# A change to a kernel

A Trainium2 kernel in raw Bass. Each change is traced through the code before it is run; then its result is given, and at the end why.

## The inputs

From the reference program:

~~~python
kernel_name = 'mk_seq_postln_d1_jaxref_r4_a4c088'
~~~

The reference program's inputs, by name, type and shape:

~~~text
L0_attn_hidden_states: float32 [2, 2048, 256]
L0_attn_w_qkv: float32 [1024, 256]
L0_attn_w_gated: float32 [512, 256]
L0_attn_w_proj: float32 [256, 512]
L0_attn_decay: float32 [8]
L0_ffn_w_gate: float32 [704, 256]
L0_ffn_w_up: float32 [704, 256]
L0_ffn_w_down: float32 [256, 704]
~~~

## The kernel

This version passes the check below. Parts that the changes do not touch are left out, as marked.

~~~python
from contextlib import ExitStack
import numpy as np
import concourse.bass as bass
from concourse import mybir
from concourse.alu_op_type import AluOpType as ALU
F32 = mybir.dt.float32
BF16 = mybir.dt.bfloat16
F32R = mybir.dt.float32r
U32 = mybir.dt.uint32
I32 = mybir.dt.int32
ACT = mybir.ActivationFunctionType
AX = mybir.AxisListType
P = 128
BATCH, SEQ, DM = 2, 2048, 256
QK, VD, HEADS = 256, 512, 8
DQ, DV = QK // HEADS, VD // HEADS
FF = 704
BLOCK = 16
KC = DM // P
CHUNKS = SEQ // P
TILES = BATCH * CHUNKS
PAIRS = QK // 2
GROUPS = 2
PER = HEADS // GROUPS
WIN = 2 * QK + 2 * VD
BANK = 512
GU = 2 * FF
GU_TILES = GU // P
VC = VD // P
FC = -(-FF // P)
F_AT = [min(P * c, FF - P) for c in range(FC)]
F_OLD = FC * P - FF
EPS = 1e-5
FP4_MAX, SCALE_MIN = 6.0, 1e-12
TIE_DOWN = 1.0 + 2.0 ** -22
EXPONENT = 0x7F800000
ROUNDER_BY, ROUNDER_FROM = 0.75 * 2.0 ** 22, 1.125 * 2.0 ** 22
FP4_STEPS = 5
RSQRT_GUESS = 0x5F3759DF
POW_STEPS = 2 + P.bit_length() - 1
POW_PITCH = 264
LOOP_FROM, LOOP_TO = 3, TILES // 2 - 1
PIECES = 2 * (LOOP_TO - LOOP_FROM)
W4 = GU_TILES * DM + KC * FF
PIECE = W4 // PIECES
assert PIECE * PIECES == W4 and PIECE % BLOCK == 0
NORMS = HEADS + 1
ZEROED = 7
NORM_STEPS = 14
def slot(h):
    return 2 * (h % PER) + h // PER
def retention_ffn(nc, x_tok, x_feat, w_in, w_proj, w_gu, w_down, decay, tables, eye, pow_dram, out):
    with ExitStack() as ctx:
        def sb(name, shape, dt=F32):
            return ctx.enter_context(nc.sbuf_tensor(name, shape, dt))
        def psum(name, shape):
            return ctx.enter_context(nc.psum_tensor(name, shape, F32))
        def sem(name):
            return ctx.enter_context(nc.semaphore(name))
        proj = psum("proj", [P, 3, BANK])
        turn = psum("turn", [P, BANK])
        score = psum("score", [P, 2, BANK])
        mixed = psum("mixed", [P, BANK])
        upd_y = psum("upd_y", [P, GROUPS * DV + DM])
        upd = upd_y[:, 0:GROUPS * DV].rearrange("p (g v) -> p g v", v=DV)
        y = upd_y[:, GROUPS * DV:]
        ident = sb("ident", [P, P])
        win_hi = sb("win_hi", [P, KC, WIN], F32R)
        win_lo = sb("win_lo", [P, KC, WIN], F32R)
        w4 = sb("w4", [P, W4])
        wgu_hi = sb("wgu_hi", [P, KC, GU], F32R)
        wgu_lo = sb("wgu_lo", [P, KC, GU], F32R)
        wdown = sb("wdown", [P, FC, DM])
        powers = sb("powers", [HEADS, POW_PITCH])
        dcol = sb("dcol", [HEADS, 1])
        dq = sb("dq", [P, GROUPS, P])
        inv_count = sb("inv_count", [P, NORMS])
        shared = sb("shared", [P, 8 * HEADS * P])
        def views(buffer, *shapes):
            parts, at = [], 0
            for shape in shapes:
                size = int(np.prod(shape))
                axes = "abc"[:len(shape)]
                dims = dict(zip(axes, shape))
                flat = buffer[:, at:at + size]
                parts.append(flat if len(shape) == 1 else flat.rearrange(f"p ({' '.join(axes)}) -> p {' '.join(axes)}", **dims))
                at += size
            return parts
        rot, vs, gate, gated, state_bd, ret, dmask, wproj = views(
            shared, (2, 2 * QK), (2, VD), (2, VD), (2, VD), (2, GROUPS, PER * DV), (HEADS, P), (HEADS, P), (VC, DM))
# ... lines 91 to 113 left out
        gatedT = sb("gatedT", [P, VC, P])
        resid = sb("resid", [P, 2, DM])
        x1 = sb("x1", [P, TILES, DM])
        def quantiser(name, cols, bufs, unit=None, rounder=None):
            unit = sb(name + "_unit", [P, bufs, cols]) if unit is None else unit
            rounder = sb(name + "_rounder", [P, bufs, cols]) if rounder is None else rounder
            return {"amax": sb(name + "_amax", [P, cols // BLOCK]), "inv": sb(name + "_inv", [P, cols // BLOCK]),
                    "scale": sb(name + "_scale", [P, bufs, cols // BLOCK]),
                    "unit": unit,
                    "rounder": rounder,
                    "step": sem(name + "_step"), "rounder_ready": sem(name + "_rounder_ready"),
                    "rounded": sem(name + "_rounded"), "ready": sem(name + "_ready"), "bufs": bufs}
        w_fp4 = quantiser("w", PIECE, 1)
        x_fp4 = quantiser("x", DM, 2)
        x_steps = sb("x_steps", [P, TILES, DM], BF16)
        x_scales = sb("x_scales", [P, TILES, DM // BLOCK])
        silu, h, h_unit, h_rounder, hq, hT, resid2, y_out = views(
            shared, (FF,), (FF,), (2, FF), (2, FF), (2, FF), (FC, P), (2, DM), (2, DM))
        h_fp4 = quantiser("h", FF, 2, h_unit, h_rounder)
        xq = sb("xq", [P, 2, DM])
        xq_hi = sb("xq_hi", [P, 2, KC, P], F32R)
        xq_lo = sb("xq_lo", [P, 2, KC, P], F32R)
        stats2 = sb("stats2", [P, 2, 6])
        pair = {k: sb(k + "2", [P, 2]) for k in ("msum", "mdif", "m2", "mean", "var", "rstd", "rsq", "shift")}
        ld_const, ld_proj, ld_w4, ld_decay = (sem(s) for s in ("ld_const", "ld_proj", "ld_w4", "ld_decay"))
        ld_win = [sem(f"ld_win{j}") for j in range(WIN // BANK)]
        pow_saved, ld_mask = sem("pow_saved"), sem("ld_mask")
        ld_xf = [sem("ld_xf0"), sem("ld_xf1")]
        ld_xt = [sem("ld_xt0"), sem("ld_xt1")]
        ld_tab = sem("ld_tab")
        stored = [sem("stored0"), sem("stored1")]
        zeroed = sem("zeroed")
        win_hi_ready, win_lo_ready = sem("win_hi_ready"), sem("win_lo_ready")
        pow_step = sem("pow_step")
# ... lines 148 to 152 left out
        scores_done, ret_ready = sem("scores_done"), sem("ret_ready")
        qd_ready, kd_ready = sem("qd_ready"), sem("kd_ready")
        out_done, upd_done = sem("out_done"), sem("upd_done")
        state_scaled, state_summed, state_placed = sem("state_scaled"), sem("state_summed"), sem("state_placed")
        head_stats_done, resid_stats_done = sem("head_stats_done"), sem("resid_stats_done")
        joint_step = sem("joint_step")
        heads_ready, normed_done, gated_ready = sem("heads_ready"), sem("normed_done"), sem("gated_ready")
        gated_turned, gatedT_ready, y_done = sem("gated_turned"), sem("gatedT_ready"), sem("y_done")
        resid_done, x1_ready = sem("resid_done"), sem("x1_ready")
        w_turned, w_hi_ready, w_lo_ready, wd_ready = sem("w_turned"), sem("w_hi_ready"), sem("w_lo_ready"), sem("wd_ready")
        xT_done, xq_hi_ready, xq_lo_ready = sem("xT_done"), sem("xq_hi_ready"), sem("xq_lo_ready")
        gu_done = [sem(f"gu{j}_done") for j in range(3)]
        silu_done = [sem("silu0_done"), sem("silu1_done")]
        h_done = [sem("h0_done"), sem("h1_done")]
        hT_done, hT_ready, z_done = sem("hT_done"), sem("hT_ready"), sem("z_done")
        resid2_done, stats2_done, pair_step = sem("resid2_done"), sem("stats2_done"), sem("pair_step")
        pair_ready, out_ready, xq_ready = sem("pair_ready"), sem("out_ready"), sem("xq_ready")
        xt_dram = x_tok.rearrange("b (c p) k -> c b p k", p=P)
        xf_dram = x_feat.rearrange("b (k p) (c t) -> c b p k t", p=P, t=P)
        tab_dram = tables.rearrange("(c p) f w j -> c p f w j", p=P)
        out_dram = out.rearrange("b (c p) k -> c b p k", p=P)
        w4_gu = w4[:, 0:GU_TILES * DM].rearrange("p (r k) -> p r k", k=DM)
        w4_down = w4[:, GU_TILES * DM:W4].rearrange("p (r k) -> p r k", k=FF)
        GU_COLS = [(BANK * j, min(BANK, GU - BANK * j)) for j in range(3)]
        G1 = FF - BANK
        U1 = BANK - G1
        GU_GROUPS = [(c, r, min(4, GU_TILES - r)) for c in range(KC) for r in range(0, GU_TILES, 4)]
        W_GROUPS = len(GU_GROUPS) + FC // 2
        W_FIRST = 3
        head_cols = lambda t: t.rearrange("p (h v) -> p h v", v=DV)
        over_blocks = lambda t: t.rearrange("p (b e) -> p b e", e=BLOCK)
        spread = lambda t: t.unsqueeze(2).to_broadcast([P, t.shape[1], BLOCK])
        def need(eng, s, value):
            if not (isinstance(value, int) and value <= 0):
                eng.wait_ge(s, value)
        def both_loops(eng, body, ffn_body, turn_weights=None):
            first, last = 2 * LOOP_FROM, 2 * LOOP_TO
            for n in range(-2, first):
                body(n, n % 2, None)
            with eng.Fori(LOOP_FROM, LOOP_TO) as i:
                for b in range(2):
                    body(2 * i + b, b, 2 * i + b - first)
            ffn_at = -2
            for n in range(last, TILES + 4):
                body(n, n % 2, None)
                if turn_weights is not None and n < TILES:
                    for group in range(W_FIRST) if n < TILES - 1 else range(W_FIRST, W_GROUPS):
                        turn_weights(group)
                while n >= TILES - 1 and ffn_at < n - TILES + 1:
                    ffn_body(ffn_at, ffn_at % 2)
                    ffn_at += 1
            for n in range(ffn_at, first):
                ffn_body(n, n % 2)
            with eng.Fori(LOOP_FROM, LOOP_TO) as i:
                for b in range(2):
                    ffn_body(2 * i + b, b)
            for n in range(last, TILES + 4):
                ffn_body(n, n % 2)
        def valid(n):
            return not isinstance(n, int) or 0 <= n < TILES
        def loads(n, b):
            return 16 * ((n - b) // 2 + 1) if isinstance(n, int) else 8 * (n - b) + 16
        block = ctx.enter_context(nc.Block())
        @block.sync
        def _(sp):
            def load_xf(c, b):
                n = 2 * c + b
                need(sp, x_hi_ready, n - 1)
                need(sp, x_lo_ready, n - 1)
                sp.dma_start(xf[:, b], xf_dram[c, b]).then_inc(ld_xf[b], 16)
            def load_xt(c, b):
                need(sp, resid_done, 2 * c + b - 1)
                sp.dma_start(xt[:, b], xt_dram[c, b]).then_inc(ld_xt[b], 16)
            def load_tab(c):
                need(sp, cos_done, 2 * c)
                need(sp, sin_done, 2 * c)
                sp.dma_start(tab[:], tab_dram[c]).then_inc(ld_tab, 16)
            load_xf(0, 0)
            sp.dma_start(dcol[:], decay.rearrange("(h a) -> h a", a=1)).then_inc(ld_decay, 16)
            load_xf(0, 1)
            load_tab(0)
            sp.dma_start(ident[:], eye).then_inc(ld_const, 16)
            sp.wait_ge(pow_step, POW_STEPS)
            sp.dma_start(pow_dram, powers[:].unsqueeze(1).to_broadcast([HEADS, P, POW_PITCH])).then_inc(pow_saved, 16)
            load_xf(1, 0)
            load_xf(1, 1)
            sp.wait_ge(pow_saved, 16)
            for g in range(GROUPS):
                src = bass.AP(tensor=pow_dram.tensor, offset=g * PER * P * POW_PITCH + P,
                             ap=[[POW_PITCH - 1, P], [P * POW_PITCH, PER], [1, P]])
                sp.dma_start(dmask[:].rearrange("p (j g) t -> p j g t", g=GROUPS)[:, :, g, :], src).then_inc(ld_mask, 16)
            for j in range(PER):
                src = bass.AP(tensor=pow_dram.tensor, offset=j * P * POW_PITCH + P + 1,
                             ap=[[0, DQ], [PER * P * POW_PITCH, GROUPS], [1, P]])
                sp.dma_start(dq[DQ * j:DQ * (j + 1)], src).then_inc(ld_mask, 16)
            for b in range(2):
                load_xt(0, b)
            sp.dma_start(wproj[:], w_proj.rearrange("(c p) n -> p c n", p=P)).then_inc(ld_proj, 16)
            sp.dma_start(w4_gu, w_gu.rearrange("(r p) k -> p r k", p=P)).then_inc(ld_w4, 16)
            sp.dma_start(w4_down, w_down.rearrange("(r p) k -> p r k", p=P)).then_inc(ld_w4, 16)
            load_tab(1)
            with sp.Fori(1, CHUNKS - 1) as c:
                load_xf(c + 1, 0)
                load_xf(c + 1, 1)
                load_xt(c, 0)
                load_tab(c + 1)
                load_xt(c, 1)
            for b in range(2):
                load_xt(CHUNKS - 1, b)
            def store(c, b):
                sp.wait_ge(out_ready, 2 * c + b + 1)
                sp.dma_start(out_dram[c, b], y_out[:, b]).then_inc(stored[b], 16)
            with sp.Fori(0, CHUNKS) as c:
                for b in range(2):
                    store(c, b)
            for b in range(2):
                sp.wait_ge(stored[b], 16 * CHUNKS)
        @block.scalar
        def _(act):
# ... lines 272 to 275 left out
            def split_x(n, b):
                act.wait_ge(ld_xf[b], loads(n, b))
                need(act, g_done, n - 1)
                act.activation(x_hi[:, b], xf[:, b], ACT.Copy).then_inc(x_hi_ready, 1)
            def copy_gatedT(n):
                act.wait_ge(gated_turned, n + 1)
                act.activation(gatedT[:].rearrange("p c t -> p (c t)"), turn[:], ACT.Copy).then_inc(gatedT_ready, 1)
            def copy_qk(n):
                act.wait_ge(qk_done, n + 1)
                need(act, cos_done, n)
                need(act, sin_done, n)
                act.activation(qk[:].rearrange("p a b j -> p (a b j)"), proj[:, 0], ACT.Copy).then_inc(qk_copied, 1)
            def make_rounder(q, n, b):
                act.wait_ge(q["step"], FP4_STEPS * (n + 1))
                act.activation(q["rounder"][:, b], q["rounder"][:, b], ACT.Copy, bias=ROUNDER_FROM, scale=ROUNDER_BY).then_inc(q["rounder_ready"], 1)
            def copy_qkT(n):
                act.wait_ge(turned, n + 1)
                need(act, scores_done, n)
                need(act, qd_ready, n)
                act.activation(qkT[:].rearrange("p c t -> p (c t)"), turn[:], ACT.Copy).then_inc(qkT_ready, 1)
            def copy_v(n, b):
                act.wait_ge(v_done, n + 1)
                need(act, upd_done, n - 1)
                act.activation(vs[:, b], proj[:, 1], ACT.Copy).then_inc(v_copied, 1)
            def open_gate(n, b):
                act.wait_ge(g_done, n + 1)
                need(act, gated_ready, n - 1)
                act.activation(gate[:, b], proj[:, 2], ACT.Silu).then_inc(gate_ready, 1)
            def normalise_heads(n):
                act.wait_ge(heads_ready, n + 1)
# ... lines 306 to 338 left out
            split_x(0, 0)
            for j in range(WIN // BANK):
                cols = slice(BANK * j, BANK * (j + 1))
                act.wait_ge(ld_win[j], 16)
                act.activation(win_hi[:, :, cols], raw[:, :, cols], ACT.Copy).then_inc(win_hi_ready, 1)
            split_x(1, 1)
            def turn_weights(group):
                act.wait_ge(w_turned, group + 1)
                if group < len(GU_GROUPS):
                    c, r, m = GU_GROUPS[group]
                    act.activation(wgu_hi[:, c, P * r:P * (r + m)], proj[:, group % 3, 0:P * m], ACT.Copy).then_inc(w_hi_ready, 1)
                    return
                c = 2 * (group - len(GU_GROUPS))
                src = proj[:, group % 3].rearrange("p (c n) -> p c n", n=DM)
                if c + 2 < FC:
                    act.activation(wdown[:, c:c + 2], src, ACT.Copy).then_inc(wd_ready, 1)
                else:
                    act.activation(wdown[:, c], src[:, 0], ACT.Copy)
                    act.activation(wdown[F_OLD:P, c + 1], src[F_OLD:P, 1], ACT.Copy).then_inc(wd_ready, 1)
            def split_xq(n, b):
                act.wait_ge(xT_done, n + 1)
                need(act, gu_done[2], n - 1)
                act.activation(xq_hi[:, b].rearrange("p c t -> p (c t)"), turn[:, 0:DM], ACT.Copy).then_inc(xq_hi_ready, 1)
            def open_ffn(n, part):
                act.wait_ge(gu_done[part], n + 1)
                need(act, h_done[1], n)
                cols = (0, BANK) if part == 0 else (BANK, FF)
                act.activation(silu[:, cols[0]:cols[1]], proj[:, part, 0:cols[1] - cols[0]], ACT.Silu).then_inc(silu_done[part], 1)
            def copy_hT(n):
                act.wait_ge(hT_done, n + 1)
                need(act, z_done, n)
                act.activation(hT[:, 0:4].rearrange("p c t -> p (c t)"), score[:, 0], ACT.Copy)
                act.activation(hT[:, 4:FC].rearrange("p c t -> p (c t)"), score[:, 1, 0:(FC - 4) * P], ACT.Copy).then_inc(hT_ready, 1)
            def norm_out(n, b):
                act.wait_ge(pair_ready, n + 2 - b)
                need(act, stored[b], loads(n, b) - 16)
                act.activation(y_out[:, b], resid2[:, b], ACT.Identity, bias=pair["shift"][:, b:b + 1], scale=pair["rstd"][:, b:b + 1]).then_inc(out_ready, 1)
            def ffn_body(n, b):
                if valid(n):
                    open_ffn(n, 0)
                if valid(n + 1):
                    split_xq(n + 1, 1 - b)
                if valid(n - 3):
                    copy_hT(n - 3)
                if valid(n - 1):
                    make_rounder(h_fp4, n - 1, 1 - b)
                if valid(n):
                    open_ffn(n, 1)
                if valid(n - 4) and b == 1:
                    norm_out(n - 5, 0)
                    norm_out(n - 4, 1)
            both_loops(act, body, ffn_body, turn_weights)
        @block.vector
        def _(dve):
            dve.memset(powers[:], 0.0).then_inc(zeroed, 1)
            dve.memset(state[:], 0.0).then_inc(zeroed, 1)
            dve.memset(state_bd[:], 0.0).then_inc(zeroed, 1)
            dve.memset(wdown[0:F_OLD, FC - 1], 0.0).then_inc(zeroed, 1)
            dve.memset(stats[:], 1.0).then_inc(zeroed, 1)
            dve.memset(inv_count[:, 0:HEADS], 1.0 / DV).then_inc(zeroed, 1)
            dve.memset(inv_count[:, HEADS:NORMS], 1.0 / DM).then_inc(zeroed, 1)
            dve.wait_ge(zeroed, ZEROED)
            dve.memset(powers[:, P:P + 1], 1.0).then_inc(pow_step, 1)
            dve.wait_ge(ld_decay, 16)
            dve.tensor_copy(powers[:, P + 1:P + 2], dcol[:]).then_inc(pow_step, 1)
            m, steps = 1, 2
            while m < P:
# ... lines 406 to 410 left out
            def rotate_cos(n, b):
                dve.wait_ge(qk_copied, n + 1)
                dve.wait_ge(ld_tab, loads(n, b))
                need(dve, rot_ready, n)
                dve.tensor_tensor(qk_cos[:], qk[:], tab[:, 0].unsqueeze(2).to_broadcast([P, 2, 2, PAIRS]), ALU.mult).then_inc(cos_done, 1)
            def rotate_sum(n, b):
# ... lines 417 to 422 left out
                dve.tensor_tensor(half[:, :, :, 0], part(qk_cos, 0), part(qk_sin, 1), ALU.subtract)
                dve.tensor_tensor(half[:, :, :, 1], part(qk_cos, 1), part(qk_sin, 0), ALU.add).then_inc(rot_ready, 1)
            def decay_scores(n):
                dve.wait_ge(scores_done, n + 1)
# ... lines 427 to 431 left out
            def add_resid(n, b):
                dve.wait_ge(y_done, n + 1)
                dve.wait_ge(ld_xt[b], loads(n, b))
                need(dve, x1_ready, n - 1)
                dve.tensor_tensor(resid[:, b], y, xt[:, b], ALU.add).then_inc(resid_done, 1)
            def resid_stats(n, b):
                dve.wait_ge(resid_done, n + 1)
                dve.bn_stats(stats[:, HEADS], resid[:, b]).then_inc(resid_stats_done, 1)
            def head_stats(n):
                dve.wait_ge(out_done, n + 1)
                for k in range(HEADS):
                    last = dve.bn_stats(stats[:, k], mixed[:, DV * k:DV * (k + 1)])
                last.then_inc(head_stats_done, 1)
            def sum_state(n, b):
                dve.wait_ge(upd_done, n + 1)
                dve.wait_ge(state_scaled, n + 1)
                need(dve, state_placed, n - 1)
                dve.tensor_tensor(state[:, b], state_s[:], upd, ALU.add).then_inc(state_summed, 1)
            def mean_sums(st, t, step):
                dve.tensor_tensor(t["msum"][:], st[:, :, 1], st[:, :, 4], ALU.add)
                dve.tensor_tensor(t["mdif"][:], st[:, :, 1], st[:, :, 4], ALU.subtract)
                dve.tensor_tensor(t["m2"][:], st[:, :, 2], st[:, :, 5], ALU.add).then_inc(step, 1)
            def mean_parts(counts, t, step, done):
                dve.wait_ge(step, done + 1)
                dve.tensor_scalar(t["mean"][:], t["msum"][:], 0.5, None, ALU.mult)
                dve.scalar_tensor_tensor(t["rsq"][:], t["mdif"][:], 0.25, t["mdif"][:], ALU.mult, ALU.mult)
                dve.tensor_tensor(t["m2"][:], t["m2"][:], counts, ALU.mult).then_inc(step, 1)
            def variance(t, step, done):
                dve.wait_ge(step, done + 2)
                dve.scalar_tensor_tensor(t["var"][:], t["rsq"][:], EPS, t["m2"][:], ALU.add, ALU.add).then_inc(step, 1)
            def guess_shift(t, step, done):
                dve.wait_ge(step, done + 3)
                dve.tensor_scalar(t["rstd"][:].bitcast(U32), t["var"][:].bitcast(U32), 1, None, ALU.logical_shift_right).then_inc(step, 1)
            def guess(t, step, done):
                dve.wait_ge(step, done + 4)
                dve.tensor_scalar(t["rstd"][:].bitcast(I32), t["rstd"][:].bitcast(I32), -1.0, float(RSQRT_GUESS), ALU.mult, ALU.add).then_inc(step, 1)
            def newton_square(k, t, step, done):
                dve.wait_ge(step, done + 3 * k + 5)
                dve.tensor_tensor(t["rsq"][:], t["rstd"][:], t["rstd"][:], ALU.mult).then_inc(step, 1)
            def newton_product(k, t, step, done):
                dve.wait_ge(step, done + 3 * k + 6)
                dve.scalar_tensor_tensor(t["rsq"][:], t["rsq"][:], -0.5, t["var"][:], ALU.mult, ALU.mult).then_inc(step, 1)
            def newton_update(k, t, step, done):
                dve.wait_ge(step, done + 3 * k + 7)
                dve.scalar_tensor_tensor(t["rstd"][:], t["rsq"][:], 1.5, t["rstd"][:], ALU.add, ALU.mult).then_inc(step, 1)
            def newton(k, t, step, done):
                newton_square(k, t, step, done)
                newton_product(k, t, step, done)
                newton_update(k, t, step, done)
# ... lines 481 to 488 left out
            def shift_heads(n):
                dve.wait_ge(joint_step, NORM_STEPS * (n + 1))
                dve.scalar_tensor_tensor(shift[:], mean[:, 0:HEADS], -1.0, rstd[:, 0:HEADS], ALU.mult, ALU.mult).then_inc(heads_ready, 1)
            def norm_x1(n, b):
                dve.wait_ge(joint_step, NORM_STEPS * (n + 3))
                dve.tensor_scalar(x1[:, n], resid[:, b], mean[:, HEADS:NORMS], rstd[:, HEADS:NORMS],
                                  ALU.subtract, ALU.mult).then_inc(x1_ready, 1)
            def block_max(q, src, n):
                dve.tensor_reduce(q["amax"][:], over_blocks(src), AX.X, ALU.max, apply_absolute_value=True).then_inc(q["step"], 1)
            def block_scale(q, n, scale):
                need(dve, q["ready"], n + 1 - q["bufs"])
                dve.wait_ge(q["step"], FP4_STEPS * n + 1)
                dve.tensor_scalar(scale, q["amax"][:], 1.0 / FP4_MAX, SCALE_MIN, ALU.mult, ALU.max)
                dve.tensor_scalar(q["inv"][:], q["amax"][:], TIE_DOWN / FP4_MAX, SCALE_MIN * TIE_DOWN, ALU.mult, ALU.max).then_inc(q["step"], 1)
            def block_inverse(q, n):
                dve.wait_ge(q["step"], FP4_STEPS * n + 2)
                dve.reciprocal(q["inv"][:], q["inv"][:]).then_inc(q["step"], 1)
            def block_unit(q, src, n, b):
                dve.wait_ge(q["step"], FP4_STEPS * n + 3)
                dve.tensor_tensor(over_blocks(q["unit"][:, b]), over_blocks(src), spread(q["inv"][:]), ALU.mult).then_inc(q["step"], 1)
            def block_exponent(q, n, b):
                dve.wait_ge(q["step"], FP4_STEPS * n + 4)
                dve.tensor_scalar(q["rounder"][:, b].bitcast(U32), q["unit"][:, b].bitcast(U32), EXPONENT, None, ALU.bitwise_and).then_inc(q["step"], 1)
            def body(n, b, piece):
# ... lines 513 to 554 left out
                if valid(n - 3):
                    block_max(x_fp4, x1[:, n - 3], n - 3)
                if isinstance(n, int) and n == 2 * LOOP_FROM - 1:
                    dve.wait_ge(ld_w4, 32)
                if piece is not None:
                    src = w4[:, bass.ds(piece * PIECE, PIECE)]
                    block_max(w_fp4, src, piece)
                    block_scale(w_fp4, piece, w_fp4["scale"][:, 0])
                    block_inverse(w_fp4, piece)
                    block_unit(w_fp4, src, piece, 0)
                    block_exponent(w_fp4, piece, 0)
            for j in range(WIN // BANK):
                cols = slice(BANK * j, BANK * (j + 1))
                dve.wait_ge(win_hi_ready, j + 1)
                dve.tensor_tensor(win_lo[:, :, cols], raw[:, :, cols], win_hi[:, :, cols].bitcast(F32), ALU.subtract).then_inc(win_lo_ready, 1)
            def turn_weights(group):
                if group < len(GU_GROUPS):
                    c, r, m = GU_GROUPS[group]
                    cols = slice(P * r, P * (r + m))
                    dve.wait_ge(w_hi_ready, group + 1)
                    dve.tensor_tensor(wgu_lo[:, c, cols], proj[:, group % 3, 0:P * m], wgu_hi[:, c, cols].bitcast(F32),
                                      ALU.subtract).then_inc(w_lo_ready, 1)
            def add_out(n, b):
                dve.wait_ge(z_done, n + 1)
                if isinstance(n, int) and n == 0:
                    dve.wait_ge(x1_ready, TILES)
                need(dve, out_ready, n - 1)
                dve.tensor_tensor(resid2[:, b], mixed[:, 0:DM], x1[:, n], ALU.add).then_inc(resid2_done, 1)
            def out_stats(n, b):
                dve.wait_ge(resid2_done, n + 1)
                dve.bn_stats(stats2[:, b], resid2[:, b]).then_inc(stats2_done, 1)
            def pair_step_of(n):
                return pair, pair_step, NORM_STEPS // 2 * (n - 1)
            def pair_mean(n):
                dve.wait_ge(stats2_done, n + 1)
                need(dve, out_ready, n - 1)
                mean_sums(stats2, pair, pair_step)
                mean_parts(inv_count[:, HEADS:NORMS].to_broadcast([P, 2]), *pair_step_of(n))
                variance(*pair_step_of(n))
            def pair_guess(n):
                guess_shift(*pair_step_of(n))
                guess(*pair_step_of(n))
            def pair_shift(n):
                dve.wait_ge(pair_step, NORM_STEPS // 2 * (n + 1))
                dve.scalar_tensor_tensor(pair["shift"][:], pair["mean"][:], -1.0, pair["rstd"][:], ALU.mult, ALU.mult).then_inc(pair_ready, 2)
            def gate_up(n):
                dve.wait_ge(silu_done[1], n + 1)
                dve.wait_ge(gu_done[1], n + 1)
                need(dve, h_fp4["step"], FP4_STEPS * n)
                dve.tensor_tensor(h[:, 0:U1], proj[:, 1, G1:BANK], silu[:, 0:U1], ALU.mult).then_inc(h_done[0], 1)
                dve.wait_ge(gu_done[2], n + 1)
                dve.tensor_tensor(h[:, U1:FF], proj[:, 2, 0:FF - U1], silu[:, U1:FF], ALU.mult).then_inc(h_done[1], 1)
            def split_xq(n, b):
                dve.wait_ge(xq_hi_ready, n + 1)
                dve.tensor_tensor(xq_lo[:, b].rearrange("p c t -> p (c t)"), turn[:, 0:DM],
                                  xq_hi[:, b].rearrange("p c t -> p (c t)").bitcast(F32), ALU.subtract).then_inc(xq_lo_ready, 1)
            def ffn_body(n, b):
                norm = valid(n - 4) and b == 1
                if valid(n - 4):
                    add_out(n - 4, b)
                if valid(n - 1):
                    for done in h_done:
                        dve.wait_ge(done, n)
                    block_max(h_fp4, h[:], n - 1)
                if valid(n - 4):
                    out_stats(n - 4, b)
                if isinstance(n, int) and n == 1:
                    dve.wait_ge(gated_turned, TILES)
                if valid(n - 1):
                    block_scale(h_fp4, n - 1, h_fp4["scale"][:, 1 - b])
                if norm:
                    pair_mean(n - 4)
                if valid(n - 1):
                    block_inverse(h_fp4, n - 1)
                if norm:
                    pair_guess(n - 4)
                if valid(n - 1):
                    block_unit(h_fp4, h[:], n - 1, 1 - b)
                if norm:
                    newton(0, *pair_step_of(n - 4))
                if valid(n - 1):
                    block_exponent(h_fp4, n - 1, 1 - b)
                if norm:
                    newton(1, *pair_step_of(n - 4))
                if valid(n + 1):
                    split_xq(n + 1, 1 - b)
                if norm:
                    newton(2, *pair_step_of(n - 4))
                    pair_shift(n - 4)
                if valid(n):
                    gate_up(n)
            both_loops(dve, body, ffn_body, turn_weights)
        @block.gpsimd
        def _(pool):
            def rotate_sin(n, b):
                pool.wait_ge(qk_copied, n + 1)
                pool.wait_ge(ld_tab, loads(n, b))
                need(pool, rot_ready, n)
                for w in range(2):
                    last = pool.tensor_tensor(qk_sin[:, w], qk[:, w], tab[:, 1, w].unsqueeze(1).to_broadcast([P, 2, PAIRS]), ALU.mult)
                last.then_inc(sin_done, 1)
            def decay_k(n, b):
                pool.wait_ge(rot_ready, n + 1)
                if isinstance(n, int) and n == 0:
                    pool.wait_ge(ld_mask, 16 * (GROUPS + PER))
                need(pool, upd_done, n)
# ... lines 661 to 666 left out
            def scale_state(n, b):
                need(pool, state_summed, n)
                if isinstance(n, int) and n == 0:
                    pool.wait_ge(zeroed, ZEROED)
                pool.tensor_tensor(state_s[:], state[:, b], dq[:, :, P - 1].unsqueeze(2).to_broadcast([P, GROUPS, DV]),
                                   ALU.mult).then_inc(state_scaled, 1)
            def decay_q(n):
                pool.wait_ge(qkT_ready, n + 1)
                need(pool, out_done, n)
                pool.tensor_tensor(qdT[:], qkT[:, 0:GROUPS], dq[:], ALU.mult).then_inc(qd_ready, 1)
            def apply_gate(n, b):
                pool.wait_ge(normed_done, n + 1)
                pool.wait_ge(gate_ready, n + 1)
                need(pool, gated_turned, n - 1)
                pool.tensor_tensor(gated[:, b], normed[:], gate[:, b], ALU.mult).then_inc(gated_ready, 1)
            def round_fp4(q, n, b):
                pool.wait_ge(q["rounder_ready"], n + 1)
                pool.tensor_tensor(q["unit"][:, b], q["unit"][:, b], q["rounder"][:, b], ALU.add).then_inc(q["rounded"], 1)
                pool.wait_ge(q["rounded"], 2 * n + 1)
                pool.tensor_tensor(q["unit"][:, b], q["unit"][:, b], q["rounder"][:, b], ALU.subtract).then_inc(q["rounded"], 1)
            def rescale(q, dst, n, b):
                pool.wait_ge(q["rounded"], 2 * n + 2)
                pool.tensor_tensor(over_blocks(dst), over_blocks(q["unit"][:, b]), spread(q["scale"][:, b]), ALU.mult).then_inc(q["ready"], 1)
            def round_x1(n, b):
                pool.wait_ge(x_fp4["rounder_ready"], n + 1)
                pool.tensor_tensor(x_fp4["unit"][:, b], x_fp4["unit"][:, b], x_fp4["rounder"][:, b], ALU.add).then_inc(x_fp4["rounded"], 1)
                pool.wait_ge(x_fp4["rounded"], n + 1)
                pool.tensor_tensor(x_steps[:, n], x_fp4["unit"][:, b], x_fp4["rounder"][:, b], ALU.subtract).then_inc(x_fp4["ready"], 1)
            def split_x(n, b):
                pool.wait_ge(x_hi_ready, n + 1)
                need(pool, g_done, n - 1)
                pool.tensor_tensor(x_lo[:, b], xf[:, b], x_hi[:, b].bitcast(F32), ALU.subtract).then_inc(x_lo_ready, 1)
            def round_w4(piece):
                round_fp4(w_fp4, piece, 0)
                rescale(w_fp4, w4[:, bass.ds(piece * PIECE, PIECE)], piece, 0)
# ... lines 702 to 720 left out
            def rescale_x(n, b):
                pool.wait_ge(x_fp4["ready"], n + 1)
                need(pool, xT_done, n - 1)
                pool.tensor_tensor(over_blocks(xq[:, b]), over_blocks(x_steps[:, n]), spread(x_scales[:, n]), ALU.mult).then_inc(xq_ready, 1)
            def ffn_body(n, b):
                if valid(n + 2):
                    rescale_x(n + 2, b)
                if valid(n - 1):
                    round_fp4(h_fp4, n - 1, 1 - b)
                    need(pool, hT_done, n - 2)
                    rescale(h_fp4, hq[:, 1 - b], n - 1, 1 - b)
            both_loops(pool, body, ffn_body)
        @block.tensor
        def _(pe):
            def wide(dst, lhs_hi, lhs_lo, rhs_hi, rhs_lo, lo, width):
                parts = [(lhs_hi[:, c], r[:, c]) for c in range(KC) for r in (rhs_hi, rhs_lo)]
                parts += [(lhs_lo[:, c], rhs_hi[:, c]) for c in range(KC)]
                for k, (lhs, rhs) in enumerate(parts):
                    last = pe.matmul(dst, lhs, rhs[:, lo:lo + width], start=k == 0, stop=k == len(parts) - 1)
                return last
            def project(n, b, part, done):
                if isinstance(n, int) and n == 0:
                    pe.wait_ge(win_lo_ready, part + 1)
                wide(proj[:, part], x_hi[:, b], x_lo[:, b], win_hi, win_lo, BANK * part, BANK).then_inc(done, 1)
            def project_qk(n, b):
                pe.wait_ge(x_lo_ready, n + 1)
                need(pe, qk_copied, n)
                project(n, b, 0, qk_done)
            def project_v(n, b):
                need(pe, v_copied, n)
                project(n, b, 1, v_done)
            def project_gate(n, b):
                need(pe, gate_ready, n)
                project(n, b, 2, g_done)
            def turn_qk(n, b):
                pe.wait_ge(rot_ready, n + 1)
                need(pe, gatedT_ready, n - 1)
                for m in range(2 * GROUPS):
                    last = pe.transpose(turn[:, P * m:P * (m + 1)], rot[:, b, P * m:P * (m + 1)], ident[:])
                last.then_inc(turned, 1)
# ... lines 761 to 797 left out
            def turn_gated(n, b):
                pe.wait_ge(gated_ready, n + 1)
                if isinstance(n, int) and n >= TILES - 2:
                    pe.wait_ge(xq_lo_ready, n - TILES + 3)
                for c in range(VC):
                    last = pe.transpose(turn[:, P * c:P * (c + 1)], gated[:, b, P * c:P * (c + 1)], ident[:])
                last.then_inc(gated_turned, 1)
            def project_out(n):
# ... lines 806 to 808 left out
                need(pe, resid_done, n)
                pe.wait_ge(state_summed, n + 2 if not isinstance(n, int) else min(n + 2, TILES))
                for c in range(VC):
                    last = pe.matmul(y, gatedT[:, c], wproj[:, c], start=c == 0, stop=c == VC - 1)
# ... lines 813 to 831 left out
            pe.wait_ge(ld_const, 16)
            def turn_weights(group):
                if group == 0:
                    pe.wait_ge(w_fp4["ready"], PIECES)
                    for left in (qk_copied, v_copied, gate_ready):
                        pe.wait_ge(left, TILES)
                need(pe, w_lo_ready, group - 2)
                if group < len(GU_GROUPS):
                    c, r, count = GU_GROUPS[group]
                    for m in range(count):
                        last = pe.transpose(proj[:, group % 3, P * m:P * (m + 1)], w4_gu[:, r + m, P * c:P * (c + 1)], ident[:])
                else:
                    c = 2 * (group - len(GU_GROUPS))
                    for m in range(2):
                        for r in range(KC):
                            last = pe.transpose(proj[:, group % 3, DM * m + P * r:DM * m + P * (r + 1)],
                                                w4_down[:, r, F_AT[c + m]:F_AT[c + m] + P], ident[:])
                last.then_inc(w_turned, 1)
            def gate_up(n, b, j):
                lo, width = GU_COLS[j]
                if j == 0:
                    pe.wait_ge(xq_lo_ready, n + 1)
                    if isinstance(n, int) and n == 0:
                        pe.wait_ge(w_lo_ready, len(GU_GROUPS))
                        pe.wait_ge(wd_ready, FC // 2)
                need(pe, silu_done[0] if j == 0 else h_done[0] if j == 1 else h_done[1], n)
                wide(proj[:, j, 0:width], xq_hi[:, b], xq_lo[:, b], wgu_hi, wgu_lo, lo, width).then_inc(gu_done[j], 1)
            def turn_h(n, b):
                pe.wait_ge(h_fp4["ready"], n + 1)
                for c in range(FC):
                    last = pe.transpose(score[:, c // 4, P * (c % 4):P * (c % 4 + 1)], hq[:, b, F_AT[c]:F_AT[c] + P], ident[:])
                last.then_inc(hT_done, 1)
            def turn_xq(n, b):
                pe.wait_ge(xq_ready, n + 1)
                if isinstance(n, int) and n < 3:
                    pe.wait_ge(*((qkT_ready, TILES), (gatedT_ready, TILES - 1), (gatedT_ready, TILES))[n])
                need(pe, xq_lo_ready, n)
                for c in range(KC):
                    last = pe.transpose(turn[:, P * c:P * (c + 1)], xq[:, b, P * c:P * (c + 1)], ident[:])
                last.then_inc(xT_done, 1)
            def down(n):
                pe.wait_ge(hT_ready, n + 1)
                need(pe, resid2_done, n)
                for c in range(FC):
                    last = pe.matmul(mixed[:, 0:DM], hT[:, c], wdown[:, c], start=c == 0, stop=c == FC - 1)
                last.then_inc(z_done, 1)
            def ffn_body(n, b):
                if valid(n):
                    gate_up(n, b, 0)
                if valid(n + 1):
                    turn_xq(n + 1, 1 - b)
                if valid(n - 3):
                    turn_h(n - 3, 1 - b)
                if valid(n):
                    gate_up(n, b, 1)
                    gate_up(n, b, 2)
                if valid(n - 3):
                    down(n - 3)
            both_loops(pe, body, ffn_body, turn_weights)
def xpos_tables():
    pair = np.arange(PAIRS, dtype=np.float64)
    scale_vec = ((2.0 * pair + 0.4 * QK) / (1.4 * QK)).astype(np.float32).astype(np.float64)
    pos = np.arange(SEQ, dtype=np.float32)
    inv_freq = (1.0 / 10000.0 ** (pair / PAIRS)).astype(np.float32)
    angle = (pos[:, None] * inv_freq[None, :]).astype(np.float64)
    scale = scale_vec[None, :] ** (pos[:, None].astype(np.float64) / 512.0)
    by = (scale * DQ ** -0.5, 1.0 / scale)
    return np.stack([np.stack([f(angle) * s for s in by], 1) for f in (np.cos, np.sin)], 1).astype(np.float32)
def kernel(L0_attn_hidden_states, L0_attn_w_qkv, L0_attn_w_gated, L0_attn_w_proj, L0_attn_decay,
           L0_ffn_w_gate, L0_ffn_w_up, L0_ffn_w_down):
# ... lines 902 to 919 left out
    args = [nc.dram_tensor(f"in_{k}", v.shape, F32, kind="ExternalInput").ap() for k, v in ins.items()]
    pow_dram = nc.dram_tensor("pow_dram", (HEADS, P, POW_PITCH), F32, kind="Internal").ap()
    out = nc.dram_tensor("out", x.shape, F32, kind="ExternalOutput").ap()
# ... lines 923 to 926 left out
~~~

## The check

Each version is built for the chip and then run in the instruction-level simulator with its race detector on. The run must end, and the outputs must be finite and agree with the reference within bounds. A version can fail by a data race, a semaphore race, a deadlock, NaN or inf, wrong values, a read of memory that it has not written, or a refusal by the build. The simulator fills memory that was never written with NaN and refuses most reads of bytes that still belong to an earlier tile.

## Change 1, to the kernel above

~~~diff
--- before.py
+++ after.py
@@ -45,7 +45,7 @@
 PIECE = W4 // PIECES
 assert PIECE * PIECES == W4 and PIECE % BLOCK == 0
 NORMS = HEADS + 1
-ZEROED = 7
+ZEROED = 6
 NORM_STEPS = 14
 def slot(h):
     return 2 * (h % PER) + h // PER
@@ -70,7 +70,6 @@
         w4 = sb("w4", [P, W4])
         wgu_hi = sb("wgu_hi", [P, KC, GU], F32R)
         wgu_lo = sb("wgu_lo", [P, KC, GU], F32R)
-        wdown = sb("wdown", [P, FC, DM])
         powers = sb("powers", [HEADS, POW_PITCH])
         dcol = sb("dcol", [HEADS, 1])
         dq = sb("dq", [P, GROUPS, P])
@@ -127,8 +126,10 @@
         x_fp4 = quantiser("x", DM, 2)
         x_steps = sb("x_steps", [P, TILES, DM], BF16)
         x_scales = sb("x_scales", [P, TILES, DM // BLOCK])
-        silu, h, h_unit, h_rounder, hq, hT, resid2, y_out = views(
-            shared, (FF,), (FF,), (2, FF), (2, FF), (2, FF), (FC, P), (2, DM), (2, DM))
+        silu, h, h_unit, h_rounder, hq, resid2, y_out = views(
+            shared, (FF,), (FF,), (2, FF), (2, FF), (2, FF), (2, DM), (2, DM))
+        (hT_hi, wdown_hi), (hT_lo, wdown_lo) = (
+            views(w[:].rearrange("p c n -> p (c n)"), (2, FC * P), (FC, DM)) for w in (win_hi, win_lo))
         h_fp4 = quantiser("h", FF, 2, h_unit, h_rounder)
         xq = sb("xq", [P, 2, DM])
         xq_hi = sb("xq_hi", [P, 2, KC, P], F32R)
@@ -159,12 +160,12 @@
         heads_ready, normed_done, gated_ready = sem("heads_ready"), sem("normed_done"), sem("gated_ready")
         gated_turned, gatedT_ready, y_done = sem("gated_turned"), sem("gatedT_ready"), sem("y_done")
         resid_done, x1_ready = sem("resid_done"), sem("x1_ready")
-        w_turned, w_hi_ready, w_lo_ready, wd_ready = sem("w_turned"), sem("w_hi_ready"), sem("w_lo_ready"), sem("wd_ready")
+        w_turned, w_hi_ready, w_lo_ready = sem("w_turned"), sem("w_hi_ready"), sem("w_lo_ready")
         xT_done, xq_hi_ready, xq_lo_ready = sem("xT_done"), sem("xq_hi_ready"), sem("xq_lo_ready")
         gu_done = [sem(f"gu{j}_done") for j in range(3)]
         silu_done = [sem("silu0_done"), sem("silu1_done")]
         h_done = [sem("h0_done"), sem("h1_done")]
-        hT_done, hT_ready, z_done = sem("hT_done"), sem("hT_ready"), sem("z_done")
+        hT_done, hT_hi_ready, hT_lo_ready, z_done = sem("hT_done"), sem("hT_hi_ready"), sem("hT_lo_ready"), sem("z_done")
         resid2_done, stats2_done, pair_step = sem("resid2_done"), sem("stats2_done"), sem("pair_step")
         pair_ready, out_ready, xq_ready = sem("pair_ready"), sem("out_ready"), sem("xq_ready")
         xt_dram = x_tok.rearrange("b (c p) k -> c b p k", p=P)
@@ -206,7 +207,7 @@
             with eng.Fori(LOOP_FROM, LOOP_TO) as i:
                 for b in range(2):
                     ffn_body(2 * i + b, b)
-            for n in range(last, TILES + 4):
+            for n in range(last, TILES + 5):
                 ffn_body(n, n % 2)
         def valid(n):
             return not isinstance(n, int) or 0 <= n < TILES
@@ -349,12 +350,11 @@
                     act.activation(wgu_hi[:, c, P * r:P * (r + m)], proj[:, group % 3, 0:P * m], ACT.Copy).then_inc(w_hi_ready, 1)
                     return
                 c = 2 * (group - len(GU_GROUPS))
-                src = proj[:, group % 3].rearrange("p (c n) -> p c n", n=DM)
-                if c + 2 < FC:
-                    act.activation(wdown[:, c:c + 2], src, ACT.Copy).then_inc(wd_ready, 1)
-                else:
-                    act.activation(wdown[:, c], src[:, 0], ACT.Copy)
-                    act.activation(wdown[F_OLD:P, c + 1], src[F_OLD:P, 1], ACT.Copy).then_inc(wd_ready, 1)
+                src = proj[:, group % 3]
+                old = DM if c + 2 == FC else BANK
+                act.activation(wdown_hi[:, c:c + 2].rearrange("p c n -> p (c n)")[:, 0:old], src[:, 0:old], ACT.Copy).then_inc(w_hi_ready, 1)
+                if old < BANK:
+                    act.activation(wdown_hi[F_OLD:P, c + 1], src[F_OLD:P, old:BANK], ACT.Copy).then_inc(w_hi_ready, 1)
             def split_xq(n, b):
                 act.wait_ge(xT_done, n + 1)
                 need(act, gu_done[2], n - 1)
@@ -364,11 +364,11 @@
                 need(act, h_done[1], n)
                 cols = (0, BANK) if part == 0 else (BANK, FF)
                 act.activation(silu[:, cols[0]:cols[1]], proj[:, part, 0:cols[1] - cols[0]], ACT.Silu).then_inc(silu_done[part], 1)
-            def copy_hT(n):
+            def split_h(n, b):
                 act.wait_ge(hT_done, n + 1)
-                need(act, z_done, n)
-                act.activation(hT[:, 0:4].rearrange("p c t -> p (c t)"), score[:, 0], ACT.Copy)
-                act.activation(hT[:, 4:FC].rearrange("p c t -> p (c t)"), score[:, 1, 0:(FC - 4) * P], ACT.Copy).then_inc(hT_ready, 1)
+                need(act, z_done, n - 1)
+                act.activation(hT_hi[:, b, 0:BANK], score[:, 0], ACT.Copy)
+                act.activation(hT_hi[:, b, BANK:], score[:, 1, 0:FC * P - BANK], ACT.Copy).then_inc(hT_hi_ready, 1)
             def norm_out(n, b):
                 act.wait_ge(pair_ready, n + 2 - b)
                 need(act, stored[b], loads(n, b) - 16)
@@ -379,21 +379,20 @@
                 if valid(n + 1):
                     split_xq(n + 1, 1 - b)
                 if valid(n - 3):
-                    copy_hT(n - 3)
+                    split_h(n - 3, 1 - b)
                 if valid(n - 1):
                     make_rounder(h_fp4, n - 1, 1 - b)
                 if valid(n):
                     open_ffn(n, 1)
-                if valid(n - 4) and b == 1:
-                    norm_out(n - 5, 0)
-                    norm_out(n - 4, 1)
+                if valid(n - 5) and b == 0:
+                    norm_out(n - 6, 0)
+                    norm_out(n - 5, 1)
             both_loops(act, body, ffn_body, turn_weights)
         @block.vector
         def _(dve):
             dve.memset(powers[:], 0.0).then_inc(zeroed, 1)
             dve.memset(state[:], 0.0).then_inc(zeroed, 1)
             dve.memset(state_bd[:], 0.0).then_inc(zeroed, 1)
-            dve.memset(wdown[0:F_OLD, FC - 1], 0.0).then_inc(zeroed, 1)
             dve.memset(stats[:], 1.0).then_inc(zeroed, 1)
             dve.memset(inv_count[:, 0:HEADS], 1.0 / DV).then_inc(zeroed, 1)
             dve.memset(inv_count[:, HEADS:NORMS], 1.0 / DM).then_inc(zeroed, 1)
@@ -568,12 +567,29 @@
                 dve.wait_ge(win_hi_ready, j + 1)
                 dve.tensor_tensor(win_lo[:, :, cols], raw[:, :, cols], win_hi[:, :, cols].bitcast(F32), ALU.subtract).then_inc(win_lo_ready, 1)
             def turn_weights(group):
+                dve.wait_ge(w_hi_ready, group + 1 + (group == W_GROUPS - 1))
                 if group < len(GU_GROUPS):
                     c, r, m = GU_GROUPS[group]
                     cols = slice(P * r, P * (r + m))
-                    dve.wait_ge(w_hi_ready, group + 1)
                     dve.tensor_tensor(wgu_lo[:, c, cols], proj[:, group % 3, 0:P * m], wgu_hi[:, c, cols].bitcast(F32),
                                       ALU.subtract).then_inc(w_lo_ready, 1)
+                    return
+                c = 2 * (group - len(GU_GROUPS))
+                src = proj[:, group % 3]
+                old = DM if c + 2 == FC else BANK
+                flat = lambda t: t[:, c:c + 2].rearrange("p c n -> p (c n)")[:, 0:old]
+                last = dve.tensor_tensor(flat(wdown_lo), src[:, 0:old], flat(wdown_hi).bitcast(F32), ALU.subtract)
+                if old < BANK:
+                    dve.tensor_tensor(wdown_lo[F_OLD:P, c + 1], src[F_OLD:P, old:BANK], wdown_hi[F_OLD:P, c + 1].bitcast(F32), ALU.subtract)
+                    for part in (wdown_hi, wdown_lo):
+                        last = dve.memset(part[0:F_OLD, c + 1].bitcast(F32), 0.0)
+                last.then_inc(w_lo_ready, 1)
+            def split_h(n, b):
+                dve.wait_ge(hT_hi_ready, n + 1)
+                need(dve, z_done, n - 1)
+                dve.tensor_tensor(hT_lo[:, b, 0:BANK], score[:, 0], hT_hi[:, b, 0:BANK].bitcast(F32), ALU.subtract)
+                dve.tensor_tensor(hT_lo[:, b, BANK:], score[:, 1, 0:FC * P - BANK], hT_hi[:, b, BANK:].bitcast(F32),
+                                  ALU.subtract).then_inc(hT_lo_ready, 1)
             def add_out(n, b):
                 dve.wait_ge(z_done, n + 1)
                 if isinstance(n, int) and n == 0:
@@ -609,40 +625,42 @@
                 dve.tensor_tensor(xq_lo[:, b].rearrange("p c t -> p (c t)"), turn[:, 0:DM],
                                   xq_hi[:, b].rearrange("p c t -> p (c t)").bitcast(F32), ALU.subtract).then_inc(xq_lo_ready, 1)
             def ffn_body(n, b):
-                norm = valid(n - 4) and b == 1
-                if valid(n - 4):
-                    add_out(n - 4, b)
+                norm = valid(n - 5) and b == 0
+                if valid(n - 5):
+                    add_out(n - 5, 1 - b)
                 if valid(n - 1):
                     for done in h_done:
                         dve.wait_ge(done, n)
                     block_max(h_fp4, h[:], n - 1)
-                if valid(n - 4):
-                    out_stats(n - 4, b)
+                if valid(n - 5):
+                    out_stats(n - 5, 1 - b)
                 if isinstance(n, int) and n == 1:
                     dve.wait_ge(gated_turned, TILES)
                 if valid(n - 1):
                     block_scale(h_fp4, n - 1, h_fp4["scale"][:, 1 - b])
                 if norm:
-                    pair_mean(n - 4)
+                    pair_mean(n - 5)
                 if valid(n - 1):
                     block_inverse(h_fp4, n - 1)
                 if norm:
-                    pair_guess(n - 4)
+                    pair_guess(n - 5)
                 if valid(n - 1):
                     block_unit(h_fp4, h[:], n - 1, 1 - b)
                 if norm:
-                    newton(0, *pair_step_of(n - 4))
+                    newton(0, *pair_step_of(n - 5))
                 if valid(n - 1):
                     block_exponent(h_fp4, n - 1, 1 - b)
                 if norm:
-                    newton(1, *pair_step_of(n - 4))
+                    newton(1, *pair_step_of(n - 5))
                 if valid(n + 1):
                     split_xq(n + 1, 1 - b)
                 if norm:
-                    newton(2, *pair_step_of(n - 4))
-                    pair_shift(n - 4)
+                    newton(2, *pair_step_of(n - 5))
+                    pair_shift(n - 5)
                 if valid(n):
                     gate_up(n)
+                if valid(n - 3):
+                    split_h(n - 3, 1 - b)
             both_loops(dve, body, ffn_body, turn_weights)
         @block.gpsimd
         def _(pool):
@@ -852,12 +870,12 @@
                 if j == 0:
                     pe.wait_ge(xq_lo_ready, n + 1)
                     if isinstance(n, int) and n == 0:
-                        pe.wait_ge(w_lo_ready, len(GU_GROUPS))
-                        pe.wait_ge(wd_ready, FC // 2)
+                        pe.wait_ge(w_lo_ready, W_GROUPS)
                 need(pe, silu_done[0] if j == 0 else h_done[0] if j == 1 else h_done[1], n)
                 wide(proj[:, j, 0:width], xq_hi[:, b], xq_lo[:, b], wgu_hi, wgu_lo, lo, width).then_inc(gu_done[j], 1)
             def turn_h(n, b):
                 pe.wait_ge(h_fp4["ready"], n + 1)
+                need(pe, hT_lo_ready, n)
                 for c in range(FC):
                     last = pe.transpose(score[:, c // 4, P * (c % 4):P * (c % 4 + 1)], hq[:, b, F_AT[c]:F_AT[c] + P], ident[:])
                 last.then_inc(hT_done, 1)
@@ -869,11 +887,13 @@
                 for c in range(KC):
                     last = pe.transpose(turn[:, P * c:P * (c + 1)], xq[:, b, P * c:P * (c + 1)], ident[:])
                 last.then_inc(xT_done, 1)
-            def down(n):
-                pe.wait_ge(hT_ready, n + 1)
+            def down(n, b):
+                pe.wait_ge(hT_lo_ready, n + 1)
                 need(pe, resid2_done, n)
-                for c in range(FC):
-                    last = pe.matmul(mixed[:, 0:DM], hT[:, c], wdown[:, c], start=c == 0, stop=c == FC - 1)
+                parts = [(t[:, b, P * c:P * (c + 1)], w[:, c]) for t, w in
+                         ((hT_hi, wdown_hi), (hT_hi, wdown_lo), (hT_lo, wdown_hi)) for c in range(FC)]
+                for k, (lhs, rhs) in enumerate(parts):
+                    last = pe.matmul(mixed[:, 0:DM], lhs, rhs, start=k == 0, stop=k == len(parts) - 1)
                 last.then_inc(z_done, 1)
             def ffn_body(n, b):
                 if valid(n):
@@ -885,8 +905,8 @@
                 if valid(n):
                     gate_up(n, b, 1)
                     gate_up(n, b, 2)
-                if valid(n - 3):
-                    down(n - 3)
+                if valid(n - 4):
+                    down(n - 4, b)
             both_loops(pe, body, ffn_body, turn_weights)
 def xpos_tables():
     pair = np.arange(PAIRS, dtype=np.float64)
~~~

### Trace

1. Hunks, in order.
 - `ZEROED` goes 7 to 6, and the `wdown` buffer and its memset go.
 - `shared` loses `hT`, so `resid2` and `y_out` move down.
 - `hT_hi, wdown_hi` alias `win_hi`, and `hT_lo, wdown_lo` alias `win_lo`.
 - Semaphores `wd_ready` and `hT_ready` go; `hT_hi_ready` and `hT_lo_ready` appear.
 - The last ffn range ends at `TILES + 5`.
 - ACT: `turn_weights` writes `wdown_hi` and counts on `w_hi_ready`; `split_h` replaces `copy_hT`; `norm_out` moves to even n.
 - DVE: `turn_weights` writes `wdown_lo`; there is a new `split_h`; the output norm moves one step later.
 - PE: gate 0 waits for `W_GROUPS`, `turn_h` gains a wait, and `down` makes three products one step later.

2. Sizes. FC = 6 and F_OLD = 768 - 704 = 64. A `win` buffer holds 2 * 1536 = 3072 columns per partition. The views take 2 * 768 + 6 * 256 = 3072, an exact fit. The slice `hT_hi[:, b, BANK:]` has 256 columns, and so does `score[:, 1, 0:FC * P - BANK]`.

3. `zeroed`. The memsets left are powers, state, state_bd, stats and two of inv_count, which makes 6 increments. `ZEROED` is 6.

4. Does `wdown_hi` overwrite `win_hi` while PE still projects from it? PE group 0 waits `for left in (qk_copied, v_copied, gate_ready): pe.wait_ge(left, TILES)`. Those counts follow the 32nd projection of each part, so every matmul on win has completed. ACT writes group 6 after `act.wait_ge(w_turned, 7)`, and DVE writes after `w_hi_ready`. The early DVE reads of `win_hi` precede `win_lo_ready`, which the first projections waited on. `hT_hi` is first written after `hT_done`, later on PE's queue still. The alias is ordered.

5. Counts over nine groups (GU_GROUPS has 6, FC // 2 = 3). ACT adds 1 for each of groups 0 to 7. Group 8 has c = 4 and old = 256 and adds 2, so the total is 10. DVE waits `group + 1 + (group == W_GROUPS - 1)`, which is 8 for group 7 and 10 for group 8. `w_lo_ready` gets one increment per group, 9 in all, and `pe.wait_ge(w_lo_ready, W_GROUPS)` matches. Bank reuse: PE group 8 writes bank 2 after `w_lo_ready` >= 6, when group 5 has been read by ACT and then by DVE. Groups 3, 6 and 0 share bank 0 in the same way. ACT and DVE are never in one bank together, since DVE waits for the final ACT increment of its group. PE has by then moved to another bank.

6. Is all of the down weight written? Groups 6 and 7 cover chunks 0 to 3. Group 8 covers chunk 4 and partitions 64 to 127 of chunk 5. `part[0:F_OLD, c + 1].bitcast(F32)` zeroes the other 64 partitions in hi and lo. F_AT[5] = 576, so those partitions hold rows 576 to 639, already in chunk 4; zero is the right factor. The increment is on the last memset, and DVE is strict FIFO; its earlier instructions write disjoint bytes. Each subtract has one PSUM and one SBUF input, both starting on partition 0 or both on 64. The remaining question is whether a build check objects to an F32 memset feeding an F32R matmul. The bits are zero, which any rounding leaves alone, and the Trainium skill does not say that such a producer is refused. This stays a small risk.

7. Moved views in `shared`. `resid2` was at 6400 and is now 5632 to 6144, inside `ret` (5120 to 6144). `y_out` is 6144 to 6656, inside `dmask` (6144 to 7168). Can `ret` still be read by PE? The first write is `add_out(0)` at ffn step 5, after `z_done` >= 1. That comes from `down(0)` at step 4, behind all attention matmuls on PE; matmuls complete in program order by "TensorE: Matmul & The Clock Gate". `y_out` is first written at step 6 after `pair_ready`, which DVE raises after `dve.wait_ge(x1_ready, TILES)` and all its attention work. A Pool use of `dmask` in `decay_k` is partly left out. Were there one, it would feed `upd_done`, which `sum_state` on DVE waited for. No overlap is live.

8. hT buffers. `split_h(n - 3, 1 - b)` has buffer parity (n - 3) % 2, and `down(n - 4, b)` has parity n % 2; both match their tile. A write for tile t waits `z_done` >= t - 1, meaning down(t - 2), the former user of that buffer, is done. Both ACT and DVE carry that wait. Score: `turn_h(t)` waits `hT_lo_ready` >= t, after ACT and then DVE have read tile t - 1. Within a tile DVE waits `hT_hi_ready`, set on the second ACT copy, so banks do not collide.

9. Cycle of waits at middle step n = 10.
 - PE: gate_up 0 (10), turn_xq(11), turn_h(7) needing `hT_lo_ready` 7, gates 1 and 2, then down(6) needing `hT_lo_ready` 7 and `resid2_done` 6.
 - `hT_lo_ready` 7 comes from DVE split_h(6) at the end of step 9. That needs `z_done` 5, from down(4) at PE step 8.
 - `resid2_done` 6 is add_out(5), at the start of DVE step 10. It needs `z_done` 6, from down(5) at PE step 9.
 - ACT split_h(7) needs `hT_done` 8, the turn_h(7) just seen, and `z_done` 6. It then frees open_ffn(10, 1), and DVE gate_up(10) follows.
 - DVE split_h(7) comes after gate_up(10), and PE asks for it only at step 11.
 Every edge points backwards. In the weight groups, all three engines run 3 to 8 at the same place; ACT waits on PE, and DVE on ACT. PE waits only for group g - 3.

10. First trips of the norm. `down(0)` is at step 4, and add_out(0, 0) at step 5, still an int, so its n == 0 branch waits `x1_ready`. Step 6 is the first Fori trip: add_out(1, 1), norm on with n - 5 = 1, pair base 7 * 0 = 0, counts 1 to 7 wanted in order. Each of the two `out_ready` waits there asks a run-time 0. Is a run-time 0 or a negative value reached? ACT asks `stored[0]` >= 8 * (6 - 6) = 0 and `stored[1]` >= 8 * (1 - 1) = 0. Zero is met at once, as is `need(dve, q["ready"], piece)` at piece 0. No wait in the loop is negative.

11. Reuse: tile 2 enters resid2[0] at step 7 after `out_ready` >= 1, raised by norm_out(0) at ACT step 6. That waited `pair_ready` >= 2 from DVE step 6. Tile 3 needs 2. The pair statistics for tile 3 also need `out_ready` >= 2, so shift and rstd are not overwritten early.

12. Last trips. turn_h(31) and split_h(31) are at step 34, down(31) at 35, and add_out(31, 1) at 36, where b = 0 gives norm_out(30, 0) and norm_out(31, 1). The range 30 to 36 includes 36. `out_ready` reaches 32, as the store loop requires.

13. Values. `down` sums hi*hi, hi*lo and lo*hi: 18 matmuls of 128 by 128 on 128 by 256. One start and one stop lie in one `mixed` bank, opened after `resid2_done` >= t. The F32R operands form the same split as `wide`, and the dropped lo*lo product is tiny. Attention readers of `mixed` are past before step 4, since `hT_lo_ready` 1 follows body(35) on both ACT and DVE.

14. Weighing. The riskiest new access is weights and hT over `win_hi`/`win_lo`, closed by the `gate_ready` >= TILES wait before group 0. The F32 memset into an F32R operand is the one point left to a builder check. No certain fault has been found, so the forecast is a pass.

Verdict before the run: it passes the check (chance of passing: 85 in 100).

### Result

The version passed the check.

## Why change 1 passed

A near version failed with a data race:

~~~text
PsumBankConflict: PSUM bank conflict (core 0): DVE READ(proj) and the earlier Activation READ(proj) both use PSUM bank 2, partitions 64-95, and nothing orders them: the earlier instruction is Activation instruction #626 and engine DVE is only synchronized with Activation instructions through #625.
Prior Instruction I-556 : ACT Activation out=[dt.float32r@win_hi_set+199424:[[3072, 64], [1, 256]]] in=[dt.float32@proj_set+99584:[[1536, 64], [1, 256]], 0, 1, 0] func=ActivationFunctionType.Copy  update:S[w_hi_ready]++1
[cut]
~~~

From that version to this one:

~~~diff
--- before.py
+++ after.py
@@ -568,5 +568,5 @@
                 dve.tensor_tensor(win_lo[:, :, cols], raw[:, :, cols], win_hi[:, :, cols].bitcast(F32), ALU.subtract).then_inc(win_lo_ready, 1)
             def turn_weights(group):
-                dve.wait_ge(w_hi_ready, group + 1)
+                dve.wait_ge(w_hi_ready, group + 1 + (group == W_GROUPS - 1))
                 if group < len(GU_GROUPS):
                     c, r, m = GU_GROUPS[group]
@@ -581,5 +581,4 @@
                 last = dve.tensor_tensor(flat(wdown_lo), src[:, 0:old], flat(wdown_hi).bitcast(F32), ALU.subtract)
                 if old < BANK:
-                    dve.wait_ge(w_hi_ready, group + 2)
                     dve.tensor_tensor(wdown_lo[F_OLD:P, c + 1], src[F_OLD:P, old:BANK], wdown_hi[F_OLD:P, c + 1].bitcast(F32), ALU.subtract)
                     for part in (wdown_hi, wdown_lo):
~~~

The tightest place is group 8 of `turn_weights`. Its bank is 8 % 3 = 2 of `proj`, and ACT evacuates it in two copies. The first reads columns 0 to 255 and the second columns 256 to 511 on partitions 64 to 127. Each adds 1 to `w_hi_ready`, so the counts are 9 and then 10. DVE waits `group + 1 + (group == W_GROUPS - 1)` = 10, so both ACT reads have ended before its first subtract reads the bank.

The near version waited for 9, subtracted, and only then waited `group + 2` = 10. Its first subtract could read bank 2 while the second ACT copy was still reading it. The message names that copy: I-556, 64 partitions, 256 columns, `S[w_hi_ready]++1`. It says DVE is synchronized only through #625, while the conflict is with #626. The DVE instruction is cut from the message; it is likely the subtract into `flat(wdown_lo)`.

The columns are disjoint and both accesses are reads, yet they conflict. The PSUM page of the Trainium skill states the rule: two engines may not be in one bank and 32-partition quadrant at once, reads against reads included. The message applies the same rule.

On a chip. No chip run of this version is shown, and a pass in the simulator leaves that open.

The trace in hindsight. The forecast was right. Step 5 decided it: it counted 10 increments over the nine groups, gave DVE's wait in group 8 as 10, and concluded that ACT and DVE are never in one bank together. That is exactly what the near version broke.

One statement is false, without harm to the verdict: step 10 says counts 1 to 7 are wanted in order. The norm of a pair raises `pair_step` 14 times, so from base 0 its waits ask for 1 to 13 and `pair_shift` asks for 7 * (1 + 1) = 14; the 7 is only the pitch per tile. Step 6 left open whether the build objects to an F32 memset feeding an F32R matmul; the result settles that it does not. Step 7 rested partly on the left-out `decay_k`, with its use of `dmask` supposed rather than shown. Step 13 placed the attention readers of `mixed` and step 4 the projections by the printed waits and loop order, with some attention code unseen.

To carry over. When one PSUM bank is evacuated by two copies that each increment a semaphore, check that the next engine's first access to that bank in a 32-partition quadrant that the last copy reads waits for the last increment, even if it only reads columns that the first copy has finished with.
